# A change to a kernel

A Trainium2 kernel in Tile for eight cores. Each change is traced through the code before it is run; then its result is given, and at the end why.

## The inputs

From the reference program:

~~~python
kernel_name = 'mk_conv_preact_d1_conv_nhwc128_6d1b78'
_drawn_inputs = setup_float32
def setup_float32(seed: int = 0):
    np.random.seed(seed)
    _w = jnp.asarray
    def _rec_inputs():
        import jax
        import jax.numpy as jnp
        _gk = jax.random.key(0)
        x = -0.000125 + 0.9999 * jax.random.normal(jax.random.fold_in(_gk, 1), (16, 64, 256, 128), jnp.float32)
        return x
    x = _rec_inputs()
    def _L0_conv_setup():
        import jax, jax.numpy as jnp
        import numpy as np
        NUM_HEAD = 2
        key = jax.random.key(0)
        k1, k2, k3 = jax.random.split(key, 3)
        B, G, L, C = (16, 64, 256, 128)
        x = jax.random.normal(k1, (B, G, L, C), dtype=jnp.float32)
        W_qkv = jax.random.normal(k2, (3 * C, C), dtype=jnp.float32) * C ** (-0.5)
        b_qkv = jax.random.normal(k3, (3 * C,), dtype=jnp.float32) * 0.02
        return {'x': x, 'W_qkv': W_qkv, 'b_qkv': b_qkv}
    _L0_conv_all = _L0_conv_setup()
    _L0_conv_in = {k: v for k, v in _L0_conv_all.items() if k in ('W_qkv', 'b_qkv', )}
    del _L0_conv_all
    return {
        "x": x,
        "L0_conv_W_qkv": _L0_conv_in["W_qkv"],
        "L0_conv_b_qkv": _L0_conv_in["b_qkv"],
    }
def setup_float32(seed=0):
    import zlib
    import numpy as np
    out = dict(_drawn_inputs(seed))
    spreads = {}
    factors = {}
    for name, (base, spread) in spreads.items():
        noise = np.random.default_rng([zlib.crc32(name.encode()), seed]).standard_normal(out[name].shape)
        drawn = base * np.exp(spread * noise) if base else spread * noise
        out[name] = jnp.asarray(drawn.astype(out[name].dtype))
    for name, factor in factors.items():
        out[name] = (out[name] * factor).astype(out[name].dtype)
    return out
def setup_inputs():
    return {k: jnp.asarray(v).astype(jnp.bfloat16) for k, v in setup_float32(0).items()}
~~~

## The kernel

This version passes the check below.

~~~python
import concourse.bass as bass
import concourse.tile as tile
from concourse import mybir
from concourse.libnrt import PhysicalAddress, get_dma_mask_from_physical, logical_to_physical_core_id
from concourse.masks import make_identity
F32 = mybir.dt.float32
BF = mybir.dt.bfloat16
ALU = mybir.AluOpType
ACTF = mybir.ActivationFunctionType
AX = mybir.AxisListType
NC = 8
G8 = [list(range(NC))]
NBATCH = 16
GPC = 8
S = 6
V_BUFS = 3
N_UNITS = NBATCH * GPC // 2
rounds = [(0, 1), (1, 2)] + [(u, u + 2) for u in range(2, N_UNITS - 2, 2)] + [(62, 63), (63, 64)]
round_of = {u: r for r, (lo, hi) in enumerate(rounds) for u in range(lo, hi)}
STAT_GROUPS = [[0], [1, 2], [3]] + [[b, b + 1] for b in range(4, NBATCH, 2)]
def input_shard_spec():
    return {}
def kernel(tc, ins, outs):
    nc = tc.nc
    x, W, bqkv = ins["x"], ins["L0_conv_W_qkv"], ins["L0_conv_b_qkv"]
    out = outs[0]
    B, G, L, C = x.shape
    scale = float(C) ** -0.5
    xv = x.rearrange("b g (p j) c -> b p g (j c)", j=2)
    ov = out.rearrange("b g (p j) c -> b p g (j c)", j=2)
    import contextlib
    with contextlib.ExitStack() as st:
        const = st.enter_context(tc.sbuf_pool(name="const", bufs=1))
        work = st.enter_context(tc.sbuf_pool(name="work", bufs=3))
        spool = st.enter_context(tc.sbuf_pool(name="spool", bufs=1))
        small = st.enter_context(tc.sbuf_pool(name="small", bufs=2))
        ps_s = st.enter_context(tc.psum_pool(name="ps_s", bufs=2))
        ps_o = st.enter_context(tc.psum_pool(name="ps_o", bufs=1))
        ps_a = st.enter_context(tc.psum_pool(name="ps_a", bufs=2))
        w_sb = const.tile([128, 3, 128], BF, name="w_sb")
        nc.scalar.dma_start(out=w_sb[:], in_=W.rearrange("(t d) c -> d t c", t=3))
        b_sb = const.tile([3, 128], BF, name="b_sb")
        nc.scalar.dma_start(out=b_sb[:], in_=bqkv.rearrange("(t d) -> t d", t=3))
        bv_row = const.tile([1, 128], BF, name="bv_row")
        nc.scalar.dma_start(out=bv_row[:], in_=bqkv[256:384].rearrange("(o d) -> o d", o=1))
        pid = nc.sync.snap(nc.sync.partition_id())
        g0 = nc.sync.snap(pid * GPC)
        xs = [const.tile([128, GPC, 256], BF, name=f"x{b}") for b in range(NBATCH)]
        for h in range(4):
            nc.sync.dma_start(out=xs[0][:, 2 * h:2 * h + 2, :], in_=xv[0][:, bass.ds(g0 + 2 * h, 2), :])
        is0 = nc.sync.snap(pid == 0)
        def load(b):
            nc.sync.dma_start(out=xs[b][:], in_=xv[b][:, bass.ds(g0, GPC), :])
        load(1)
        load(2)
        def gated_load(b):
            nc.vector.memset(xs[b][0:1, 0, 0:2], 0.0)
            load(b)
        warm = const.tile([128, 512], BF, name="warm")
        nc.vector.memset(warm[:], 0.0)
        ident = const.tile([128, 128], BF, name="ident")
        make_identity(nc, ident[:])
        identf = const.tile([128, 128], F32, name="identf")
        nc.vector.tensor_copy(identf[:], ident[:])
        blk = const.tile([128, 128], F32, name="blk")
        nc.vector.reduce_sum(
            blk[:, 0:32], ident[:].rearrange("p (g e) -> p g e", e=4), axis=AX.X)
        blk2 = const.tile([128, 32, 4], F32, name="blk2")
        nc.vector.tensor_copy(blk2[:], blk[:, 0:32].unsqueeze(2).to_broadcast([128, 32, 4]))
        n_el = float(4 * G * L)
        sel = const.tile([2 * NC, 2], F32, name="sel")
        nc.vector.reduce_sum(sel[:], identf[0:2 * NC, 0:2 * NC].rearrange("p (r t) -> p t r", t=2), axis=AX.X)
        nc.vector.tensor_scalar(sel[:], sel[:], 1.0 / n_el, None, op0=ALU.mult)
        diag = const.tile([128, 64], F32, name="diag")
        nc.vector.tensor_tensor(diag[:], identf[:, 0:64], identf[:, 64:128], op=ALU.add)
        ones_c = const.tile([128, 1], BF, name="ones_c")
        nc.vector.memset(ones_c[:], 1.0)
        ones_r = const.tile([1, 128], BF, name="ones_r")
        nc.vector.memset(ones_r[:], 1.0)
        mhalf = const.tile([128, 16], F32, name="mhalf")
        nc.gpsimd.memset(mhalf[:], -0.5)
        vbufs = []
        for i in range(V_BUFS):
            v = const.tile([128, 4, 2, 65], BF, name=f"v{i}")
            nc.gpsimd.memset(v[:, :, :, 64:65], 1.0)
            vbufs.append(v)
        wT = const.tile([128, 3, 128], BF, name="wT")
        bT = const.tile([128, 3], F32, name="bT")
        bv = const.tile([128, 128], F32, name="bv")
        def prepare_weights():
            pw = ps_a.tile([128, 1024], BF, name="pa", tag="pa")
            for t in range(3):
                nc.tensor.transpose(pw[:, t * 128:(t + 1) * 128], w_sb[:, t, :], ident[:])
            nc.vector.tensor_copy(wT[:].rearrange("p t d -> p (t d)"), pw[:, 0:384])
            pb = ps_a.tile([128, 1024], BF, name="pa", tag="pa")
            nc.tensor.transpose(pb[:, 0:3], b_sb[:], ident[0:3, 0:3])
            nc.vector.tensor_copy(bT[:], pb[:, 0:3])
            pbv = ps_a.tile([128, 512], F32, name="pa", tag="pa")
            nc.tensor.matmul(pbv[:, 0:128], lhsT=ones_r[:], rhs=bv_row[:], start=True, stop=True)
            nc.vector.tensor_copy(bv[:], pbv[:, 0:128])
        mv = const.tile([128, NBATCH, 2], F32, name="mv")
        acc = ps_o.tile([128, 2, 512], F32, name="acc")
        xt = acc[:].rearrange("p n f -> p (n f)").bitcast(BF).rearrange("p (n f) -> p n f", n=2)[:, :, 768:1024]
        SG = {}
        group_of = {b: gi for gi, bs in enumerate(STAT_GROUPS) for b in bs}
        def gram_pe(b, h):
            n = GPC
            for k in range(n):
                kk = h * n + k
                ch = xs[b][:, kk // 2, (kk % 2) * 128:(kk % 2) * 128 + 128]
                for e in range(2):
                    half = ch[:, e * 64:e * 64 + 64]
                    nc.tensor.matmul(acc[e * 64:e * 64 + 64, h, 260:324], lhsT=half, rhs=half, start=(k == 0), stop=(k == n - 1), skip_group_check=True)
                for e in range(2):
                    half = ch[:, e * 64:e * 64 + 64]
                    nc.tensor.matmul(acc[e * 64:e * 64 + 64, h, 324:325], lhsT=half, rhs=ones_c[:], start=False, stop=(k == n - 1), skip_group_check=True)
        def gram_dve(b, h):
            sm = small.tile([128, 2], F32, name="sm", bufs=4)
            dg = small.tile([128, 64], F32, name="dg")
            nc.vector.tensor_tensor(dg[:], acc[:, h, 260:324], diag[:], op=ALU.mult)
            nc.vector.tensor_copy(sm[:, 0:1], acc[:, h, 324:325])
            nc.vector.reduce_sum(sm[:, 1:2], dg[:], axis=AX.X)
            SG["sm", b, h] = sm
        def group_pe(b):
            sms = [SG.pop(("sm", b, h)) for h in range(2)]
            pst = ps_a.tile([128, 512], F32, name="pa", tag="pa")
            for h in range(2):
                nc.tensor.matmul(pst[0:2, 0:128], lhsT=sms[h][:], rhs=blk2[:].rearrange("p g e -> p (g e)"), start=(h == 0), stop=(h == 1))
            SG["pst", b] = pst
        def group_dve(b):
            gi = group_of[b]
            bs = STAT_GROUPS[gi]
            nb, i = len(bs), bs.index(b)
            if i == 0:
                SG["mine", gi] = spool.tile([2, nb, 128], F32, name=f"mine{gi}", tag=f"mine{nb}")
                SG["every", gi] = spool.tile([2 * NC, nb, 128], F32, name=f"every{gi}", tag=f"every{nb}")
            nc.vector.tensor_copy(SG["mine", gi][:, i, :], SG.pop(("pst", b))[0:2, 0:128])
        def send_stats(gi):
            mine, every = SG["mine", gi], SG["every", gi]
            with tc.collective(replica_groups=G8, shared_outs=[every[:]], sems=1, stream="stat") as cc:
                inc = cc.remote_dma_broadcast_einops(
                    every[:].rearrange("p n f -> p (n f)"), mine[:].rearrange("p n f -> p (n f)"),
                    remote_sem=cc.sems[0], repeat="R p f -> S (R p) f")
                cc.wait_inc(cc.sems[0], inc, acquire=[every[:]])
        def stats_pe(gi):
            every, bs = SG["every", gi], STAT_GROUPS[gi]
            for i in range(len(bs)):
                nc.tensor.matmul(acc[:, 1, 330 + 2 * i:332 + 2 * i], lhsT=every[:, i, :], rhs=sel[:], start=True, stop=True)
        def stats_fin(gi):
            bs = STAT_GROUPS[gi]
            nb = len(bs)
            m = small.tile([128, nb, 2], F32, name="m", tag=f"m{nb}")
            nc.vector.tensor_copy(m[:].rearrange("p n t -> p (n t)"), acc[:, 1, 330:330 + 2 * nb])
            eng = nc.gpsimd
            var = small.tile([128, nb], F32, name="var", tag=f"var{nb}")
            eng.tensor_tensor(var[:], m[:, :, 0], m[:, :, 0], op=ALU.mult)
            eng.tensor_tensor(var[:], m[:, :, 1], var[:], op=ALU.subtract)
            eng.tensor_scalar(var[:], var[:], 0.0, 1e-5, op0=ALU.max, op1=ALU.add)
            eng.tensor_tensor(mv[:, bs[0]:bs[0] + nb, 1], var[:], mhalf[:, 0:nb], op=ALU.pow)
            eng.tensor_copy(mv[:, bs[0]:bs[0] + nb, 0], m[:, :, 0])
        def finish_stats(gi):
            stats_pe(gi)
            stats_fin(gi)
        rz_all = const.tile([128, N_UNITS, 8], F32, name="rz_all")
        T = {}
        def tr(u):
            if u >= N_UNITS:
                return
            b, p = u // 4, u % 4
            for i in range(4):
                nc.tensor.transpose(xt[:, i // 2, (i % 2) * 128:(i % 2) * 128 + 128], xs[b][:, 2 * p + i // 2, (i % 2) * 128:(i % 2) * 128 + 128], ident[:])
        def norm(u):
            if u >= N_UNITS:
                return
            b = u // 4
            xn = work.tile([128, 512], BF, name="xn")
            nc.vector.tensor_scalar(xn[:].rearrange("p (n f) -> p n f", n=2), xt, mv[:, b, 0:1], mv[:, b, 1:2], op0=ALU.subtract, op1=ALU.mult)
            T["xn", u] = xn
        def k_pe(u):
            if u >= N_UNITS:
                return
            pk = ps_a.tile([128, 512], F32, name="pa", tag="pa")
            nc.tensor.matmul(pk[:], lhsT=wT[:, 1, :], rhs=T["xn", u][:], start=True, stop=True)
            T["pk", u] = pk
        def q_pe(u):
            if u >= N_UNITS:
                return
            pq = ps_a.tile([128, 512], F32, name="pa", tag="pa")
            nc.tensor.matmul(pq[:], lhsT=wT[:, 0, :], rhs=T["xn", u][:], start=True, stop=True)
            T["pq", u] = pq
        def k_act(u):
            if u >= N_UNITS:
                return
            k = work.tile([128, 512], BF, name="k")
            nc.scalar.activation(k[:], T.pop(("pk", u))[:], ACTF.Identity, bias=bT[:, 1:2])
            T["k", u] = k
        def q_dve(u):
            if u >= N_UNITS:
                return
            q = work.tile([128, 512], BF, name="q")
            nc.vector.tensor_scalar(q[:], T.pop(("pq", u))[:], bT[:, 0:1], None, op0=ALU.add)
            T["q", u] = q
        def v_pe(u):
            if u >= N_UNITS:
                return
            xn = T.pop(("xn", u))
            pv = ps_a.tile([128, 512], F32, name="pa", tag="pa")
            for i in range(4):
                nc.tensor.matmul(pv[:, i * 128:(i + 1) * 128], lhsT=xn[:, i * 128:(i + 1) * 128], rhs=wT[:, 2, :], start=True, stop=True)
            T["pv", u] = pv
        def v_dve(u):
            if u >= N_UNITS:
                return
            v = vbufs[u % V_BUFS]
            nc.vector.tensor_tensor(
                v[:, :, :, 0:64], T.pop(("pv", u))[:].rearrange("p (i h c) -> p i h c", i=4, h=2),
                bv[:].rearrange("p (o h c) -> p o h c", o=1, h=2).to_broadcast([128, 4, 2, 64]), op=ALU.add)
        def score(u, n):
            if u >= N_UNITS:
                return
            q, k = T["q", u], T["k", u]
            s = ps_s.tile([128, 2, 2, 256], F32, name="s")
            for m in range(2):
                for h in range(2):
                    nc.tensor.matmul(
                        s[:, h, m, :], lhsT=k[h * 64:h * 64 + 64, n * 256 + m * 128:n * 256 + m * 128 + 128],
                        rhs=q[h * 64:h * 64 + 64, n * 256:n * 256 + 256], start=True, stop=True)
            T["s", u, n] = s
        def expo(u, n):
            if u >= N_UNITS:
                return
            p = work.tile([128, 2, 2, 256], BF, name="p", bufs=4)
            nc.scalar.activation(p[:], T.pop(("s", u, n))[:], ACTF.Exp, scale=scale)
            T["p", u, n] = p
        def attend(u, n):
            if not 0 <= u < N_UNITS:
                return
            p, v = T.pop(("p", u, n)), vbufs[u % V_BUFS]
            for j in range(2):
                for h in range(2):
                    g = j * 2 + h
                    for m in range(2):
                        nc.tensor.matmul(
                            acc[:, n, g * 65:g * 65 + 65], lhsT=p[:, h, m, j * 128:j * 128 + 128],
                            rhs=v[:, n * 2 + m, h, :], start=(m == 0), stop=(m == 1))
        ov4 = acc[:, :, 0:260].rearrange("p n (g e) -> p n g e", e=65)
        def rz_of(u):
            return rz_all[:, u, :].rearrange("p (n g o) -> p n g o", n=2, o=1)
        def recip(u):
            if 0 <= u < N_UNITS:
                nc.vector.reciprocal(rz_of(u), ov4[:, :, :, 64:65])
        def divide(u):
            if 0 <= u < N_UNITS:
                t = work.tile([128, 2, 4, 64], F32, name="t", bufs=4)
                nc.vector.tensor_tensor(t[:], ov4[:, :, :, 0:64], rz_of(u).to_broadcast([128, 2, 4, 64]), op=ALU.mult)
                T["t", u] = t
        def residual(u):
            if not 0 <= u < N_UNITS:
                return
            b, pr = u // 4, u % 4
            r = round_of[u]
            lo = rounds[r][0]
            if u == lo:
                T["ot", r] = work.tile([128, 1024], BF, name="ot", bufs=4)
            o_t = T["ot", r]
            nc.gpsimd.tensor_tensor(
                o_t[:, (u - lo) * 512:(u - lo + 1) * 512], T.pop(("t", u))[:].rearrange("p n g c -> p (n g c)"),
                xs[b][:, 2 * pr:2 * pr + 2, :].rearrange("p n f -> p (n f)"), op=ALU.add)
            if u == rounds[r][1] - 1:
                send_round(r, T.pop(("ot", r)))
        recv = [[const.tile([128, 1024], BF, name=f"recv{s}_{k}") for k in range(NC - 1)] for s in range(S)]
        piggy = {}
        def send_round(r, o_t):
            lo, hi = rounds[r]
            gi = piggy.get(r)
            stat = [SG["every", gi][:]] if gi is not None else []
            b, p0, w = lo // 4, lo % 4, (hi - lo) * 512
            rs = recv[r % S]
            with tc.collective(replica_groups=G8, shared_outs=[t[:] for t in rs] + stat, sems=1 + len(stat), stream=f"d{r % 2}", alternate_barrier_sems=True) as cc:
                if stat:
                    mine, every = SG["mine", gi], SG["every", gi]
                    inc = cc.remote_dma_broadcast_einops(
                        every[:].rearrange("p n f -> p (n f)"), mine[:].rearrange("p n f -> p (n f)"),
                        remote_sem=cc.sems[1], repeat="R p f -> S (R p) f")
                    cc.wait_inc(cc.sems[1], inc, acquire=stat)
                for arm in tc.SwitchCoreId([mybir.EngineType.Pool], n=128):
                    rank = arm.logical % NC
                    if rank == 0:
                        cc.wait_entry_barrier(synchronizes=[t[:] for t in rs])
                        n = 0
                        for lg in range(1, NC):
                            src = logical_to_physical_core_id(arm.logical + lg, 0, trn_type="TRN2")
                            n += bin(get_dma_mask_from_physical(src, arm.pa.phys)).count("1")
                        cc.wait_inc(cc.sems[0], n, acquire=[t[:] for t in rs])
                    else:
                        root = logical_to_physical_core_id(arm.logical - rank, 0, trn_type="TRN2")
                        mask = get_dma_mask_from_physical(arm.pa.phys, root)
                        cc.remote_dma(rs[rank - 1][:, 0:w], o_t[:, 0:w], remote_sem=cc.sems[0],
                                      pid=PhysicalAddress.from_phys(root).pnc, routing_id=arm.pa.rid, dma_engine_mask=mask)
            ng = 2 * (hi - lo)
            step = min(ng, 4)
            for k in range(NC):
                src = (o_t if k == 0 else rs[k - 1])[:, 0:w].rearrange("p (n f) -> p n f", f=256)
                gs = k * GPC + 2 * p0
                for i in range(0, ng, step):
                    nc.sync.dma_start(out=ov[b][:, gs + i:gs + i + step, :], in_=src[:, i:i + step, :], cond=is0)
        ET = mybir.EngineType
        pe_todo, dve_todo, end_todo = {}, {}, {}
        def at(todo, u, f, *args):
            todo.setdefault(u, []).append(lambda: f(*args))
        def plan(gi, halves, at_unit, fin):
            (r,) = [i for i, (lo, hi) in enumerate(rounds) if hi == at_unit]
            piggy[r] = gi
            for b, (h0, h1) in zip(STAT_GROUPS[gi], halves):
                for h, u in enumerate((h0, h1)):
                    at(pe_todo, u, gram_pe, b, h)
                    at(dve_todo, u + 1, gram_dve, b, h)
                at(end_todo, h1 + 2, group_pe, b)
                at(end_todo, h1 + 2, group_dve, b)
            at(end_todo, fin, stats_pe, gi)
            at(end_todo, fin, stats_fin, gi)
        plan(2, [(0, 1)], 4, 7)
        plan(3, [(2, 3), (4, 5)], 8, 11)
        plan(4, [(6, 7), (9, 11)], 14, 18)
        plan(5, [(14, 16), (18, 20)], 24, 27)
        plan(6, [(22, 24), (26, 28)], 32, 35)
        plan(7, [(30, 32), (34, 36)], 40, 43)
        plan(8, [(38, 40), (42, 44)], 48, 51)
        loads = {u: u + 11 for u in range(NBATCH - 11)}
        def warm_up(n):
            wp = ps_s.tile([128, 2, 2, 256], F32, name="s")
            for _ in range(n):
                nc.tensor.matmul(wp[:, 0, :, :].rearrange("p m l -> p (m l)"), lhsT=warm[:, 0:128], rhs=warm[:], start=True, stop=True)
        with tc.manual_schedule(engines={ET.PE, ET.Activation, ET.DVE, ET.Pool}):
            warm_up(10)
            gram_pe(0, 0)
            gram_pe(0, 1)
            warm_up(2)
            gram_dve(0, 0)
            gram_dve(0, 1)
            group_pe(0)
            group_dve(0)
            send_stats(0)
            for b in range(3, 7):
                gated_load(b)
            prepare_weights()
            tr(0)
            gram_pe(1, 0)
            gram_pe(1, 1)
            gram_dve(1, 0)
            gram_dve(1, 1)
            warm_up(2)
            group_pe(1)
            group_dve(1)
            gram_pe(2, 0)
            gram_pe(2, 1)
            gram_dve(2, 0)
            gram_dve(2, 1)
            warm_up(2)
            group_pe(2)
            group_dve(2)
            warm_up(2)
            finish_stats(0)
            send_stats(1)
            warm_up(4)
            norm(0)
            for b in range(7, 11):
                gated_load(b)
            k_pe(0)
            q_pe(0)
            k_act(0)
            tr(1)
            q_dve(0)
            norm(1)
            score(0, 0)
            v_pe(0)
            tr(2)
            v_dve(0)
            k_pe(1)
            q_pe(1)
            k_act(1)
            norm(2)
            q_dve(1)
            tr(3)
            for u in range(N_UNITS + 1):
                if u == 1:
                    finish_stats(1)
                if u in loads:
                    gated_load(loads[u])
                attend(u - 1, 1)
                k_pe(u + 2)
                score(u, 1)
                q_pe(u + 2)
                expo(u, 0)
                recip(u - 1)
                norm(u + 3)
                divide(u - 1)
                for f in dve_todo.get(u, ()):
                    f()
                residual(u - 1)
                k_act(u + 2)
                q_dve(u + 2)
                score(u + 1, 0)
                v_pe(u + 1)
                tr(u + 4)
                v_dve(u + 1)
                attend(u, 0)
                expo(u, 1)
                for todo in (pe_todo, end_todo):
                    for f in todo.get(u, ()):
                        f()
~~~

## The check

Each version is built for the chip and then run in the instruction-level simulator with its race detector on. The run must end, and the outputs must be finite and agree with the reference within bounds. A version can fail by a data race, a semaphore race, a deadlock, NaN or inf, wrong values, a read of memory that it has not written, or a refusal by the build. The simulator fills memory that was never written with NaN and refuses most reads of bytes that still belong to an earlier tile. Tile gives a tile its slot at its first write; tiles of one tag take their slots in the order in which the code first writes them, while other ready work may be reordered; a deadlock over slots is found when the kernel is built.

## Change 1, to the kernel above

~~~diff
--- before.py
+++ after.py
@@ -262,13 +262,29 @@
             lo = rounds[r][0]
             if u == lo:
                 T["ot", r] = work.tile([128, 1024], BF, name="ot", bufs=4)
+            if u == N_UNITS - 1:
+                check_range(len(CHUNKS) - 1)
+                nc.vector.tensor_reduce(T["ot", r][:, 512:513], okc[:], axis=AX.X, op=ALU.min)
             o_t = T["ot", r]
             nc.gpsimd.tensor_tensor(
                 o_t[:, (u - lo) * 512:(u - lo + 1) * 512], T.pop(("t", u))[:].rearrange("p n g c -> p (n g c)"),
                 xs[b][:, 2 * pr:2 * pr + 2, :].rearrange("p n f -> p (n f)"), op=ALU.add)
             if u == rounds[r][1] - 1:
-                send_round(r, T.pop(("ot", r)))
+                send_round(r, T["ot", r])
         recv = [[const.tile([128, 1024], BF, name=f"recv{s}_{k}") for k in range(NC - 1)] for s in range(S)]
+        last_recv = recv[(len(rounds) - 1) % S]
+        for t in last_recv:
+            nc.gpsimd.memset(t[:, 512:514], 1.0)
+        CHUNKS = [(0, 32), (32, 56), (56, 64)]
+        okc = const.tile([128, len(CHUNKS)], F32, name="okc")
+        def check_range(i):
+            lo, hi = CHUNKS[i]
+            z = rz_all[:, lo:hi, :].rearrange("p u e -> p (u e)")
+            n = (hi - lo) * 8
+            ge = small.tile([128, 256], F32, name="ge", bufs=1)
+            nc.vector.tensor_scalar(ge[:, 0:n], z, 1e-25, None, op0=ALU.is_ge)
+            nc.vector.scalar_tensor_tensor(ge[:, 0:n], z, 1e25, ge[:, 0:n], op0=ALU.is_le, op1=ALU.mult)
+            nc.vector.tensor_reduce(okc[:, i:i + 1], ge[:, 0:n], axis=AX.X, op=ALU.min)
         piggy = {}
         def send_round(r, o_t):
             lo, hi = rounds[r]
@@ -295,7 +311,8 @@
                     else:
                         root = logical_to_physical_core_id(arm.logical - rank, 0, trn_type="TRN2")
                         mask = get_dma_mask_from_physical(arm.pa.phys, root)
-                        cc.remote_dma(rs[rank - 1][:, 0:w], o_t[:, 0:w], remote_sem=cc.sems[0],
+                        sw = w + (2 if r == len(rounds) - 1 else 0)
+                        cc.remote_dma(rs[rank - 1][:, 0:sw], o_t[:, 0:sw], remote_sem=cc.sems[0],
                                       pid=PhysicalAddress.from_phys(root).pnc, routing_id=arm.pa.rid, dma_engine_mask=mask)
             ng = 2 * (hi - lo)
             step = min(ng, 4)
@@ -326,6 +343,8 @@
         plan(6, [(22, 24), (26, 28)], 32, 35)
         plan(7, [(30, 32), (34, 36)], 40, 43)
         plan(8, [(38, 40), (42, 44)], 48, 51)
+        at(dve_todo, 53, check_range, 0)
+        at(dve_todo, 58, check_range, 1)
         loads = {u: u + 11 for u in range(NBATCH - 11)}
         def warm_up(n):
             wp = ps_s.tile([128, 2, 2, 256], F32, name="s")
@@ -409,3 +428,64 @@
                 for todo in (pe_todo, end_todo):
                     for f in todo.get(u, ()):
                         f()
+        fl = ps_a.tile([128, 512], F32, name="pa", tag="pa")
+        flags = [T["ot", len(rounds) - 1]] + last_recv
+        for i, t in enumerate(flags):
+            nc.tensor.matmul(fl[0:1, 0:1], lhsT=t[:, 512:513], rhs=ones_c[:], start=(i == 0), stop=(i == NC - 1))
+        bad = const.tile([1, 1], mybir.dt.int32, name="bad")
+        nc.vector.tensor_scalar(bad[:], fl[0:1, 0:1], 128.0 * NC - 0.5, None, op0=ALU.is_lt)
+        bad_reg = nc.values_load(bad[0:1, 0:1], min_val=0, max_val=1)
+        with tc.If(bad_reg != 0):
+            with tc.For_i(0, B, 1) as ib:
+                mvb = small.tile([128, 1, 2], F32, name="mvb", bufs=1)
+                nc.vector.tensor_copy(mvb[:], mv[:, bass.ds(ib, 1), :])
+                with tc.For_i(0, G, 1) as ig:
+                    safe_row(nc, work, small, ps_s, ps_a, xv, ov, ib, ig, mvb, ident, wT, bT, bv, scale)
+def safe_row(nc, work, small, ps_s, ps_a, xv, ov, ib, ig, mvb, ident, wT, bT, bv, scale):
+    xf = work.tile([128, 1, 1, 256], BF, name="sx", tag="k")
+    nc.sync.dma_start(out=xf[:], in_=xv.rearrange("b p g f -> p b g f")[:, bass.ds(ib, 1), bass.ds(ig, 1), :])
+    x = xf[:].rearrange("p b g f -> p (b g f)")
+    px = ps_a.tile([128, 1024], BF, name="pa", tag="pa")
+    for j in range(2):
+        nc.tensor.transpose(px[:, j * 128:j * 128 + 128], x[:, j * 128:j * 128 + 128], ident[:])
+    xn = work.tile([128, 256], BF, name="sxn", tag="xn")
+    nc.vector.tensor_scalar(xn[:], px[:, 0:256], mvb[:, 0, 0:1], mvb[:, 0, 1:2], op0=ALU.subtract, op1=ALU.mult)
+    qk = work.tile([128, 2, 256], BF, name="sqk", tag="q")
+    pq = ps_a.tile([128, 512], F32, name="pa", tag="pa")
+    for t in range(2):
+        nc.tensor.matmul(pq[:, t * 256:t * 256 + 256], lhsT=wT[:, t, :], rhs=xn[:], start=True, stop=True)
+        nc.vector.tensor_scalar(qk[:, t, :], pq[:, t * 256:t * 256 + 256], bT[:, t:t + 1], None, op0=ALU.add)
+    v = work.tile([128, 2, 128], BF, name="sv", tag="ot", bufs=4)
+    pv = ps_a.tile([128, 512], F32, name="pa", tag="pa")
+    for j in range(2):
+        nc.tensor.matmul(pv[:, j * 128:j * 128 + 128], lhsT=xn[:, j * 128:j * 128 + 128], rhs=wT[:, 2, :], start=True, stop=True)
+        nc.vector.tensor_tensor(v[:, j, :], pv[:, j * 128:j * 128 + 128], bv[:], op=ALU.add)
+    s = ps_s.tile([128, 4, 256], F32, name="s")
+    for j in range(2):
+        for h in range(2):
+            hs = slice(h * 64, h * 64 + 64)
+            nc.tensor.matmul(s[:, j * 2 + h, :], lhsT=qk[hs, 0, j * 128:j * 128 + 128], rhs=qk[hs, 1, :], start=True, stop=True)
+    top = small.tile([128, 4], F32, name="stop", bufs=1)
+    nc.vector.reduce_max(top[:], s[:], axis=AX.X)
+    nc.vector.tensor_scalar(top[:], top[:], -scale, None, op0=ALU.mult)
+    p = work.tile([128, 4, 256], BF, name="sp", tag="p", bufs=4)
+    for e in range(4):
+        nc.scalar.activation(p[:, e, :], s[:, e, :], ACTF.Exp, scale=scale, bias=top[:, e:e + 1])
+    z = small.tile([128, 4], F32, name="sz", bufs=1)
+    nc.vector.reduce_sum(z[:], p[:], axis=AX.X)
+    nc.vector.reciprocal(z[:], z[:])
+    pT = work.tile([128, 8, 128], BF, name="spT", tag="p", bufs=4)
+    pp = ps_a.tile([128, 1024], BF, name="pa", tag="pa")
+    for e in range(4):
+        for m in range(2):
+            nc.tensor.transpose(pp[:, (e * 2 + m) * 128:(e * 2 + m + 1) * 128], p[:, e, m * 128:m * 128 + 128], ident[:])
+    nc.vector.tensor_copy(pT[:].rearrange("p e f -> p (e f)"), pp[:])
+    po = ps_a.tile([128, 512], F32, name="pa", tag="pa")
+    for e in range(4):
+        for m in range(2):
+            nc.tensor.matmul(po[:, e * 64:e * 64 + 64], lhsT=pT[:, e * 2 + m, :], rhs=v[:, m, (e % 2) * 64:(e % 2) * 64 + 64], start=(m == 0), stop=(m == 1))
+    t = work.tile([128, 4, 64], F32, name="st", tag="t", bufs=4)
+    nc.vector.tensor_tensor(t[:], po[:, 0:256].rearrange("p (e c) -> p e c", e=4), z[:].unsqueeze(2).to_broadcast([128, 4, 64]), op=ALU.mult)
+    o = work.tile([128, 1, 1, 256], BF, name="so", tag="k")
+    nc.vector.tensor_tensor(o[:].rearrange("p b g f -> p (b g f)"), t[:].rearrange("p e c -> p (e c)"), x, op=ALU.add)
+    nc.sync.dma_start(out=ov.rearrange("b p g f -> p b g f")[:, bass.ds(ib, 1), bass.ds(ig, 1), :], in_=o[:])
~~~

### Trace

1. The diff, hunk by hunk.
- `residual`: at `u == N_UNITS - 1` it calls `check_range(2)` and writes `T["ot", r][:, 512:513]` on DVE. `T.pop` becomes `T[...]`, so the last `ot` tiles stay referenced.
- After `recv`: Pool memsets columns 512:514 of `recv[(len(rounds)-1) % S]`; adds `CHUNKS`, `okc`, `check_range` and a new `small` tag `ge` (1 KiB).
- `send_round`: a source and destination width `sw`, 2 columns wider in the last round.
- Plan: `check_range(0)` at unit 53, `check_range(1)` at unit 58.
- Tail: `fl` in `ps_a`, eight matmuls, `bad`, a register load, `tc.If` and two `For_i` around `safe_row`, which reuses tags `k`, `xn`, `q`, `ot`, `p`, `t`, `pa`, `s`.

2. Round numbers. `rounds` holds 2 + 30 + 2 = 34 entries, because `range(2, 62, 2)` has 30 values. The last is r = 33 = (63, 64), so lo = 63 and w = (64 - 63) * 512 = 512. The receive set is 33 % 6 = 3. The `ot` tag has 4 slots, and one `ot` tile is made per round. Tile 33 therefore takes the slot of tile 29, whose round (56, 58) has two units and fills all 1024 columns.

3. Are names bound before use? `residual` refers to `check_range`, `CHUNKS` and `okc`, which are defined later in `kernel`, but the body first runs inside the unit loop, after those definitions. `safe_row` is a module-level function called at build time. All names resolve.

4. Does `check_range` read written data? At u = 53 `recip(52)` has been issued before the `dve_todo` list runs, and chunk 0 needs units 0..31. At u = 58 `recip(57)` is done, and chunk 1 needs 32..55. At u = 64 `recip(63)` precedes `residual(63)`, and chunk 2 needs 56..63. Each unit writes 8 values and the slices are n = 256, 192 and 64 columns, within `ge`'s 256. The three `okc` columns are therefore all written before the final `tensor_reduce`. Tile supplies the DVE waits for these same-engine reads.

5. Are these DVE operands legal? `tensor_scalar` and `scalar_tensor_tensor` have SBUF operands that start at partition 0, so no quadrant mismatch arises. The in-place second op uses identical input and output patterns. The final reduce is a min into bf16: it selects a value of 0 or 1, which bf16 holds exactly, and it does not accumulate a sum.

6. What does the last `ot` tile contain when it is sent? The tile is created by `work.tile([128, 1024], BF, name="ot", bufs=4)`, at u == lo == 63. Two instructions write it:
- `nc.vector.tensor_reduce(T["ot", r][:, 512:513], ...)` writes column 512 only.
- `nc.gpsimd.tensor_tensor(o_t[:, (u - lo) * 512:(u - lo + 1) * 512], ...)` with u - lo = 0 writes columns 0..511.

The written range is columns 0..512, that is bytes 0..1025 of each partition.

7. What does the send read? `sw = w + (2 if r == len(rounds) - 1 else 0)` gives 514, and `cc.remote_dma(rs[rank - 1][:, 0:sw], o_t[:, 0:sw], ...)` reads columns 0..513, bytes 0..1027. Column 513, bytes 1026..1027, has no writer in this tile. The memset that covers 512:514 is on `last_recv`, a different tile, at the destination; no line does the same to `o_t`.

8. Could the slot's history make column 513 valid? By step 2 the slot last held tile 29, which wrote columns 512..1023 for unit 57. The bytes of column 513 belong to that earlier tile, and tile 33 never overwrites them. Under the check's stated rule such a read is refused, and without an earlier tenant it would be unwritten memory. Either way the read lies outside what tile 33 holds. The arm executes on every rank from 1 to 7, so no data condition or schedule avoids it; the sends on those seven cores are unconditional.

9. Would the stray column harm anything numerically? The tail matmul takes `t[:, 512:513]` only, and the output DMAs take `0:w`. Column 513 is never used, so the failure is the read itself, not a wrong value.

10. Receive side. Set 3 is written at rounds 3, 9, ..., 27 with w = 1024, then at 33 with 514 columns. On the root, column 512 then carries each sender's flag. On other ranks no line writes `recv` after the memset, so it stays 1.0. The root waits for the count on `cc.sems[0]` with `acquire` on all of `rs`, so the wider transfer is inside the acquired tiles. The count is built from `get_dma_mask_from_physical`, one bit per engine, and does not depend on the width.

11. First writer of `ot` tile 33 is now DVE rather than Pool. DVE has to wait for tile 29's release, which needs its send and the root's output DMAs. Those depend on work issued about six units earlier, none of it behind this DVE instruction. No cycle appears.

12. Tail. Eight matmuls with K = 128 sum to 1024 when all flags are 1, above 1023.5, so `bad` is 0 and the branch is skipped. `fl` is one accumulation chain in one bank with `start` only at i = 0. PSUM stays at 4 + 2 + 2 = 8 banks, and `safe_row`'s `s` of 4 * 256 fp32 equals the tag's 4 KiB. Its transposes write bf16 at unit step with even runs that start on a 4-byte boundary, which the Trainium skill's PSUM page gives as the case where every element lands at its own address. The expansion of `values_load`, `tc.If` and dynamic slices is not printed.

13. Space. About 64 KiB of `xs`, 84 KiB of `recv`, 33 KiB of `work` and roughly 16 KiB of the rest come to about 197 KiB, and the growth is a little over 1 KiB. The Trainium skill's SBUF page puts the usable size near 208 KiB per partition.

14. Weighing. The one certain fault on every schedule is column 513 of the last `ot` tile, read by `o_t[:, 0:sw]` with sw = 514 while only columns 0..512 are written. The branch code carries an unseen-builder risk of refusal, which ranks below. The forecast is a refused read of another tile's bytes in the last round's remote send.

Verdict before the run: it reads memory that it has not written, or goes out of bounds (chance of passing: 12 in 100).

### Result

The version read memory that it had not written, or went out of bounds.

~~~text
concourse.bass_interp.WorkerFailure: Worker process crashed during simulation: 2 (exit code 1), 3 (exit code 1), 4 (exit code 1), 5 (exit code 1), 6 (exit code 1), 7 (exit code 1), 8 (exit code 1)
Worker 2 raised RuntimeError: Attempt to read data for sbuf tensor ot_10290 (id: 605) accessed memory that's potentially conflicting with
- ot_9346 (line 264, id: 567)
(The other workers' errors are in this exception's `raised`, and on stderr.)
~~~

## Trying a fix

Steps 6 to 8 found this. ot_10290 (id 605) is the round-33 tile whose column 513 `o_t[:, 0:sw]` reads; ot_9346 (id 567) is likely round 29's tile. Workers 2 to 8 likely are the seven sending ranks. The repair writes column 513 before the send.

~~~diff
--- before.py
+++ after.py
@@ -266,4 +266,5 @@
                 check_range(len(CHUNKS) - 1)
                 nc.vector.tensor_reduce(T["ot", r][:, 512:513], okc[:], axis=AX.X, op=ALU.min)
+                nc.vector.memset(T["ot", r][:, 513:514], 1.0)
             o_t = T["ot", r]
             nc.gpsimd.tensor_tensor(
~~~

With columns 0..511 from Pool, 512 from the reduce and 513 from the memset, all 514 columns that the last send reads belong to the new tile. The memset adds no space and follows the reduce on DVE, so it adds no new slot wait. The remaining risk is in the tail, which the crash may have hidden: the register load, `tc.If` and the nested loops with dynamic slices. That risk is moderate. Chance of passing: 76 in 100.

The patched version passed the check.

The pass confirms that column 513 was what the check refused and that building the tail is accepted; the patched version was not run on a chip. The patch cures the fault: all 514 columns sent now belong to the tile. It gives up nothing of the change and costs one DVE write of a column that nothing uses. The code shows no other place to mend. The pass proves nothing about results from `safe_row`, whose branch the flags should leave untaken.

## Why change 1 failed

The rule comes from the check: most reads may not touch bytes that still belong to an earlier tile, this send's among them. Before the change each send read `0:w`, exactly the columns that the Pool adds of its round had written, so a last tile filled only halfway was safe. By the code only the checker objects: column 513 lands in the root's receive tiles, where nothing reads it, so the patch changes no value that the outputs or the flag use.

The trace in hindsight. Steps 6 and 7 decided it, and step 8 foresaw the earlier tenant. Step 9's finding that column 513 is unused explains why the fault is harmless in value. Step 12 left the expansion of `values_load`, `tc.If` and the dynamic slices open; the patched version keeps those lines, so the check accepts the build. Its flag is presumably not raised there, so the values from `safe_row` were not shown.

To carry over. When a change widens any read of a tile, a DMA or a remote send included, compare the full width read with the columns written in the source tile itself, above all in a round that fills the tile only partly. A memset on the destination tiles does not cover the source.
